# A change to a kernel

A Trainium2 kernel in raw Bass. Each change is traced through the code before it is run; then its result is given, and at the end why.

## The inputs

From the reference program:

~~~python
kernel_name = 'mk_conv_preact_d2_conv_nchw48_2c24cf'
~~~

The reference program's inputs, by name, type and shape:

~~~text
x: float32 [2, 48, 512, 512]
L0_conv_qkv_w: float32 [144, 48, 1, 1]
L0_conv_dw_w: float32 [144, 1, 3, 3]
L0_conv_proj_w: float32 [48, 48, 1, 1]
L0_conv_temperature: float32 [8, 1, 1]
L1_conv_down_w: float32 [48, 48, 5]
L1_conv_down_b: float32 [48]
L1_conv_right_w: float32 [48, 48, 5]
L1_conv_right_b: float32 [48]
L1_conv_left_w: float32 [48, 48, 5]
L1_conv_left_b: float32 [48]
~~~

## The kernel

This version passes the check below. Parts that the changes do not touch are left out, as marked.

~~~python
from contextlib import ExitStack
import concourse.bass as bass
from concourse import mybir
F32 = mybir.dt.float32
F32R = mybir.dt.float32r
ALU = mybir.AluOpType
ACT = mybir.ActivationFunctionType
AX = mybir.AxisListType
B, C, H, W = 2, 48, 512, 512
HEADS = 8
HC = C // HEADS
N = 4
TOK = W // N
HD = HC * N * N
ODD = 64
PP = ODD + C
# ... lines 17 to 30 stand in the diff
            gstat, gsel, g112, ident, out):
    def dram(name, shape):
        return nc.dram_tensor(name, shape, F32).ap()
    v_blocks = dram("v_blocks", (B, G, HD, HEADS, NB * TOK))
    x1_scan = dram("x1_scan", (G, PP, T, B, W2))
    x1_rows = dram("x1_rows", (B, G, PP, NP, W))
    d_rows = dram("d_rows", (G, PP, T, B, W2))
    u_cols = dram("u_cols", (G, PP, B, H // 2, T))
    r_cols = dram("r_cols", (G, PP, T, B, H // 2))
    l_cols = dram("l_cols", (G, PP, B, H // 2, T))
    with ExitStack() as whole:
        def sem(name):
# ... lines 43 to 66 stand in the diff
        steps_sems = [[sem(f"{name}{b}") for b in range(B)] for name in ("conv_done", "low_done", "rough_ready", "hi_ready",
                                                                  "state_done", "lo_ready")]
        scan(nc, sem, steps_sems, "down", down_w, down_b, x1_scan, d_rows, gn1_scale, gn1_bias)
        scan(nc, sem, steps_sems, "up", down_w, down_b, d_rows, u_cols, None, None)
        scan(nc, sem, steps_sems, "right", right_w, right_b, u_cols, r_cols, None, None)
        scan(nc, sem, steps_sems, "left", left_w, left_b, r_cols, l_cols, None, None)
        final_sum(nc, sem, x1_rows, l_cols, out)
def inverse_root(nc, link, out, value, root):
    link(nc.vector.reciprocal(out, root))
    link(nc.vector.tensor_tensor(out, out, value, ALU.mult))
# ... lines 77 to 88 stand in the diff
            return ctx.enter_context(nc.sbuf_tensor(name, shape, F32))
        xs = sb("xs", [BC, 2, CH])
# ... lines 91 to 112 stand in the diff
                sp.dma_start(xs[:, 0], xv[:, 0]).then_inc(chunk[0], 16)
                sp.dma_start(xs[:, 1], xv[:, 1]).then_inc(chunk[1], 16)
                sp.dma_start(gstat_sb[:], gstat).then_inc(params, 16)
                sp.dma_start(gsel_sb[:], gsel).then_inc(params, 16)
# ... lines 117 to 136 stand in the diff
                        for j in range(PER):
                            last = nc.vector.bn_stats(stats[:, bass.ds((2 * i + s) * PER + j, 1), :],
                                                      xs[:, s, j * FM:(j + 1) * FM])
                        last.then_inc(chunk_used[s], 1)
                n = [0]
                def link(ins):
                    n[0] += 1
                    ins.then_inc(dv_step, 1)
                    v.wait_ge(dv_step, n[0])
                v.wait_ge(chunk_used[1], NCH // 2)
                link(nc.vector.bn_aggr(mv[:], stats[:]))
                nc.vector.tensor_copy(diff[:], mv[:, 0:1]).then_inc(mean_ready, 1)
                v.wait_ge(group_mean, 1)
                link(nc.vector.tensor_tensor(diff[:], mv[:, 0:1], ps_mean[:, 0:1], ALU.subtract))
# ... lines 151 to 173 stand in the diff
                nc.scalar.activation(root[:], var[:], ACT.Sqrt).then_inc(root_ready, 1)
            @block.tensor
            def _(pe):
                pe.wait_ge(params, 16 * NPARAM)
# ... lines 178 to 206 stand in the diff
        sumsq = sb("sumsq", [TOK, B, HQ, HD])
        ones = sb("ones", [TOK, HD])
        gram_sb = sb("gram_sb", [HD, B, HEADS, HD])
        with ExitStack() as inner:
            def sbi(name, shape, dt=F32):
# ... lines 212 to 220 stand in the diff
            sq = sbi("sq", [TOK, HQ * HD])
            zero_row = sbi("zero_row", [TOK, 512])
            conv_ps = psum("conv_ps", [TOK, 2, N, 256])
            gram_ps = psum("gram_ps", [HD, 2, 512])
            vt_ps = psum("vt_ps", [HD, HEADS, TOK])
            tiles_clear, zero_ready, sums_clear = sem("tiles_clear"), sem("zero_ready"), sem("sums_clear")
# ... lines 227 to 270 stand in the diff
                            act.wait_ge(v_stored[b][half], 16 * g)
                        act.wait_ge(vt_done[b], n + 1)
                        nc.scalar.copy(v_out[:, half, :, i % 2, :], vt_ps[:]).then_inc(vt_moved[b], 1)
                        if i % 2:
                            act.wait_ge(vt_moved[b], n + 1)
# ... lines 276 to 291 stand in the diff
                                    act.wait_ge(vt_done[b], n - 1)
                                act.wait_ge(conv_done[b], N * n + dy + 1)
                                move(nc.scalar.copy, i % 2, dy).then_inc(act_moved[b], 1)
# ... lines 295 to 317 stand in the diff
                def _(pe):
                    def gram_block(b, n, slot):
                        pe.wait_ge(act_moved[b], 2 * n + 2)
                        pe.wait_ge(dve_moved[b], 2 * n + 2)
                        for h in range(HEADS):
                            last = nc.tensor.matmul(gram_ps[:, h // 4, (h % 4) * HD:(h % 4 + 1) * HD],
                                                    flat(qk[:, slot, 2 * h]), flat(qk[:, slot, 2 * h + 1]),
                                                    start=False, stop=False, skip_group_check=True)
                        last.then_inc(gram_done[b], 1)
                    def v_transposes(b, n, slot):
# ... lines 328 to 437 stand in the diff
def softmax(nc, sem, sumsq, ones, gram_sb, temp, eye, attT):
    HQ = 2 * HEADS
    with ExitStack() as ctx:
        def sb(name, shape):
            return ctx.enter_context(nc.sbuf_tensor(name, shape, F32))
        temp_sb = sb("temp_sb", [HD, HEADS])
        rnorm = sb("rnorm", [HD, B, HQ])
        norm2 = sb("norm2", [HD, HQ])
        norm = sb("norm", [HD, HQ])
# ... lines 447 to 449 left out
        top = sb("top", [HD, HEADS])
        total = sb("total", [HD, HEADS])
        ps = ctx.enter_context(nc.psum_tensor("att_ps", [HD, 2, 512], F32))
        params, norms, scaled = sem("att_params"), sem("norms"), sem("diag_ready")
# ... lines 454 to 456 left out
        with nc.Block() as block:
# ... lines 458 to 461 left out
            def _(v):
                n = [0]
                def link(ins):
                    n[0] += 1
                    ins.then_inc(step, 1)
                    v.wait_ge(step, n[0])
                v.wait_ge(params, 16)
                for b in range(B):
# ... lines 470 to 475 left out
                    for h in range(HEADS):
                        ins = nc.vector.tensor_scalar(diag[:, h], eye[0:HD, 0:HD], rnorm[:, b, 2 * h + 1:2 * h + 2], None, ALU.mult)
                    ins.then_inc(scaled, 1)
                    v.wait_ge(spread, b + 1)
                    for h in range(HEADS):
                        ins = nc.vector.tensor_scalar(att[:, h], gram_sb[:, b, h], rnorm[:, b, 2 * h:2 * h + 1], None, ALU.mult)
# ... lines 482 to 520 left out
def mix_values(nc, sem, b, x, projT, eye, attT, v_blocks, x1_scan, x1_rows, x1_stats):
    NM = N * N // 2
    NBANK = 4
    with ExitStack() as ctx:
        def sb(name, shape):
            return ctx.enter_context(nc.sbuf_tensor(f"{name}_b{b}", shape, F32))
# ... lines 527 to 535 left out
        a_ps = ctx.enter_context(nc.psum_tensor(f"a_ps{b}", [TOK, 2, 512], F32))
        t_ps = ctx.enter_context(nc.psum_tensor(f"t_ps{b}", [PP, NM, TOK], F32))
        o_ps = ctx.enter_context(nc.psum_tensor(f"o_ps{b}", [PP, NBANK, 512], F32))
        cleared, proj_in = s_("mix_cleared"), s_("proj_in")
# ... lines 540 to 626 left out
                def rows(g, s, dy):
                    act.wait_ge(summed, NM * g + 2 * dy + 2)
                    for q in range(2):
                        ins = nc.scalar.copy(
                            rows_t[ODD * (dy % 2):ODD * (dy % 2) + C, s, dy // 2:NP:2, q:W:2],
                            scan_t[ODD * q:ODD * q + C, s, dy:T:N, :])
                    ins.then_inc(rows_done, 1)
# ... lines 634 to 684 left out
                def group(g, s, first, free):
                    for i in range(NB):
                        if not first:
                            if i == 0:
                                v.wait_ge(res_landed[1 - s], 16 * (g - 1 - (1 - s)) + 32)
                                if free is not None:
                                    v.wait_ge(scan_out[1 - s], free)
                                    v.wait_ge(rows_done, N * (g - 2))
                            sums(g - 1, 1 - s, i)
# ... lines 694 to 708 left out
        var = ctx.enter_context(nc.sbuf_tensor("gn1_var", [PP, B], F32))
        mv = ctx.enter_context(nc.sbuf_tensor("gn1_mv", [PP, B, 2], F32))
        off = ctx.enter_context(nc.sbuf_tensor("gn1_off", [PP, B], F32))
        gm = ctx.enter_context(nc.sbuf_tensor("gn1_gm", [PP, B], F32))
        root = ctx.enter_context(nc.sbuf_tensor("gn1_root", [PP, B], F32))
        sum_ready, root_ready = sem("gn1_sum_ready"), sem("gn1_root_ready")
        ps = ctx.enter_context(nc.psum_tensor("gn1_ps", [PP, 2, 512], F32))
        step, mean_ready, group_mean, var_ready, group_var = (
            sem("gn1_step"), sem("gn1_mean_ready"), sem("gn1_group_mean"), sem("gn1_var_ready"), sem("gn1_group_var"))
# ... lines 718 to 721 left out
                def link(ins):
                    n[0] += 1
                    ins.then_inc(step, 1)
                    v.wait_ge(step, n[0])
# ... lines 726 to 748 left out
def scan(nc, sem, steps, way, taps, bias, src, dst, scale1, bias1):
# ... lines 750 to 753 left out
    norm = scale1 is not None
    relaid = way in ("up", "left")
    with ExitStack() as ctx:
        def sb(name, shape, dt=F32):
            return ctx.enter_context(nc.sbuf_tensor(f"{way}_{name}", shape, dt))
# ... lines 759 to 763 left out
        hi = sb("hi", [PP, B, 2, LP + 2], F32R)
        lo = sb("lo", [PP, B, LP + 2], F32R)
        w_sb = sb("taps", [PP, 3, PP])
        w_hi = sb("taps_hi", [PP, 3, PP], F32R)
        w_lo = sb("taps_lo", [PP, 3, PP], F32R)
        b_sb = sb("bias", [PP, 1])
        ring = sb("ring", [PP, RING, B, LP]) if relaid else None
        ps = ctx.enter_context(nc.psum_tensor(f"{way}_ps", [PP, B, 512], F32))
        ps_low = ctx.enter_context(nc.psum_tensor(f"{way}_ps_low", [PP, B, 512], F32))
        cleared, params, taps_ready = s_("cleared"), s_("params"), s_("taps_ready")
        loaded = [s_("loaded0"), s_("loaded1")]
        stored = [s_("stored0"), s_("stored1")]
        normed = s_("normed") if norm else None
        laid = s_("laid") if relaid else None
        conv_done, low_done, rough_ready, hi_ready, state_done, lo_ready = steps
        before_here = WAYS.index(way)
        convs0, states0 = (W - 1) * before_here, W * before_here
        LOADS = 2 if way == "up" else 1
# ... lines 782 to 991 left out
def final_sum(nc, sem, x1_rows, l_cols, out):
    with ExitStack() as ctx:
        def sb(name, shape):
            return ctx.enter_context(nc.sbuf_tensor(name, shape, F32))
# ... lines 996 to 998 left out
        landed = [sem("fin_in0"), sem("fin_in1")]
        added = sem("fin_added")
        stored = [sem("fin_stored0"), sem("fin_stored1")]
        with nc.Block() as block:
            @block.sync
            def _(sp):
                def load(g, b):
                    sp.dma_start(res[:, b], x1_rows[b, bass.ds(g, 1)].rearrange("g p h w -> (g p) h w")).then_inc(landed[b], 16)
                    sp.dma_start(lt[:, b].rearrange("p c h t -> p c (h t)"),
                                 l_cols[:, :, b, bass.ds(NP * g, NP)].rearrange("c p h t -> p c (h t)")).then_inc(landed[b], 16)
# ... lines 1009 to 1016 left out
                def group(g, first):
                    for b in range(B):
                        v.wait_ge(landed[b], 32 * g + 32)
                        if not first:
                            v.wait_ge(stored[b], 32 * g)
                        nc.vector.tensor_tensor(o_t[:, b].rearrange("p h (c t) -> p h c t", t=T),
                                                res[:, b].rearrange("p h (c t) -> p h c t", t=T),
                                                lt[:, b].rearrange("p c h t -> p h c t"), ALU.add).then_inc(added, 1)
# ... lines 1025 to 1028 left out
            def _(act):
                with act.Fori(0, G) as g:
                    for b in range(B):
                        act.wait_ge(added, 2 * g + b + 1)
                        dst = out[b].rearrange("c (m two) w -> two c m w", two=2)
                        for r in range(2):
                            act.dma_start(dst[r, :, bass.ds(NP * g, NP)], o_t[ODD * r:ODD * r + C, b]).then_inc(stored[b], 16)
                for b in range(B):
                    act.wait_ge(stored[b], 32 * G)
def constants():
    import numpy as np
    parts = 128 // (B * 16)
# ... lines 1041 to 1052 stand in the diff
def kernel(**inputs):
    import numpy as np
    import concourse.bacc as bacc
    from concourse.bass_utils import run_bass_kernel_spmd as run
    a = {k: np.asarray(v) for k, v in inputs.items()}
    qkv = a["L0_conv_qkv_w"].reshape(3, HEADS, HC, C)
    dw = a["L0_conv_dw_w"].reshape(3, HEADS, HC, 3, 3)[..., ::-1]
    arrays = {
        "x": a["x"],
        "wqkv": np.concatenate([qkv[:2].transpose(3, 1, 0, 2).reshape(C, 2 * C), qkv[2].reshape(C, C).T], 1),
# ... lines 1063 to 1078 left out
~~~

## The check

Each version is built for the chip and then run in the instruction-level simulator with its race detector on. The run must end, and the outputs must be finite and agree with the reference within bounds. A version can fail by a data race, a semaphore race, a deadlock, NaN or inf, wrong values, a read of memory that it has not written, or a refusal by the build. The simulator fills memory that was never written with NaN and refuses most reads of bytes that still belong to an earlier tile. The race detector takes semaphore waits and drains, with what follows from them, as order. Queue order serves between TensorE's matmuls and transposes, except in the row-tile case below; on another engine it does not order a compute instruction's write after an earlier compute instruction's read, whatever the distance. It also counts as data races, when nothing orders them, two engines on one PSUM bank and 32-partition quadrant, reads included; two matmuls from different row tiles of one tiling mode into one bank and quadrant; and two Pool instructions in which different Q7 cores both read or both write the same 16 partitions, the cores being counted from each operand's start partition. A wait on an engine's compute instruction covers its earlier compute instructions. Most reads of SBUF or PSUM bytes last written under another tensor's name are refused, padding included.

## Change 1, to the kernel above

~~~diff
--- before.py
+++ after.py
@@ -17,14 +17,12 @@
 T = 16
 G = H // T
 NP = T // 2
-NQ = NP + 1
 NB = T // N
 W2 = W // 2
 K = 5
 GN_EPS = 1e-5
 WAYS = ("down", "up", "right", "left")
 GROUP = C // 16
-CFG = 4
 def flat(ap):
     return ap.rearrange("p a b -> p (a b)")
 def program(nc, x, wqkv, dwqkv, projT, temp, down_w, down_b, right_w, right_b, left_w, left_b,
@@ -43,24 +41,21 @@
             return whole.enter_context(nc.semaphore(name))
         def keep(name, shape, dt=F32):
             return whole.enter_context(nc.sbuf_tensor(name, shape, dt))
-        w_high = keep("w_high", [PP, CFG, 3, 3 * C], F32R)
-        w_low = keep("w_low", [PP, CFG, 3, 3 * C], F32R)
-        gn0_scale = keep("gn0_scale", [PP, B])
-        gn0_bias = keep("gn0_bias", [PP, B])
-        top_scale = keep("top_scale", [PP, B, G])
-        top_bias = keep("top_bias", [PP, B, G])
-        end_scale = keep("end_scale", [PP, B, G])
-        end_bias = keep("end_bias", [PP, B, G])
+        tap_high = keep("tap_high", [128, B, 3, 3 * C], F32R)
+        tap_low = keep("tap_low", [128, B, 3, 3 * C], F32R)
+        edge_high = keep("edge_high", [128, B, 2, 3 * C], F32R)
+        edge_low = keep("edge_low", [64, B, 2, 3 * C], F32R)
+        mean0 = keep("mean0", [128, 2, B])
+        negmean0 = keep("negmean0", [128, 2, B])
         attT = keep("attT", [HD, B, HEADS, HD])
         x1_stats = keep("x1_stats", [PP, B, G * NP, 6])
         gn1_scale = keep("gn1_scale", [PP, B])
         gn1_bias = keep("gn1_bias", [PP, B])
         g112_sb = keep("g112_sb", [PP, PP])
         eye = keep("eye", [TOK, TOK])
-        setup_and_stats(nc, sem, x, wqkv, dwqkv, gstat, gsel, g112, ident, w_high, w_low, g112_sb, eye,
-                        gn0_scale, gn0_bias, top_scale, top_bias, end_scale, end_bias)
-        norm0 = (gn0_scale, gn0_bias, top_scale, top_bias, end_scale, end_bias)
-        attention(nc, sem, x, w_high, w_low, norm0, temp, eye, v_blocks, attT)
+        setup_and_stats(nc, sem, x, wqkv, dwqkv, gstat, gsel, g112, ident, tap_high, tap_low, edge_high, edge_low,
+                        mean0, negmean0, g112_sb, eye)
+        attention(nc, sem, x, tap_high, tap_low, edge_high, edge_low, mean0, negmean0, temp, eye, v_blocks, attT)
         for b in range(B):
             mix_values(nc, sem, b, x, projT, eye, attT, v_blocks, x1_scan, x1_rows, x1_stats)
         combine_stats(nc, sem, x1_stats, g112_sb, gn1_scale, gn1_bias)
@@ -77,12 +72,13 @@
     link(nc.vector.tensor_tensor(out, out, root, ALU.add))
     link(nc.vector.tensor_scalar(out, out, 0.5, None, ALU.mult))
     link(nc.vector.reciprocal(out, out))
-def setup_and_stats(nc, sem, x, wqkv, dwqkv, gstat, gsel, g112, ident, w_high, w_low, g112_sb, eye,
-                    gn0_scale, gn0_bias, top_scale, top_bias, end_scale, end_bias):
+def setup_and_stats(nc, sem, x, wqkv, dwqkv, gstat, gsel, g112, ident, tap_high, tap_low, edge_high, edge_low,
+                    mean0, negmean0, g112_sb, eye):
     CH, FM = 8192, 512
     BC = 128
     NCH = B * C * H * W // BC // CH
     PER = CH // FM
+    QKV = 3 * C
     xv = x.rearrange("b c h w -> (b c h w)").rearrange("(p n f) -> p n f", p=BC, f=CH)
     with ExitStack() as ctx:
         def sb(name, shape):
@@ -91,22 +87,25 @@
         stats = sb("stats", [BC, NCH * PER, 6])
         mv = sb("mv", [BC, 2])
         diff = sb("diff", [BC, 1])
-        var = sb("var", [PP, B])
-        root = sb("root", [PP, B])
+        var = sb("var", [128, 2, B])
+        root = sb("root", [128, 2, B])
+        scale = sb("scale", [128, 2, B])
         gstat_sb = sb("gstat_sb", [BC, BC])
-        gsel_sb = sb("gsel_sb", [BC, B, PP])
-        w1 = sb("w1", [PP, 3 * C])
-        dw = sb("dw", [PP, CFG, 3, 3 * C])
-        dense = sb("dense", [PP, CFG, 3, 3 * C])
+        gsel_sb = sb("gsel_sb", [BC, 2, B, 128])
+        w1 = sb("w1", [128, 2, QKV])
+        dw = sb("dw", [128, 3, QKV])
+        dwe = sb("dwe", [128, 2, QKV])
+        tap_f = sb("tap_f", [128, B, 3, QKV])
+        edge_f = sb("edge_f", [128, B, 2, QKV])
         ps_mean = ctx.enter_context(nc.psum_tensor("ps_mean", [BC, 512], F32))
-        ps_sel = ctx.enter_context(nc.psum_tensor("ps_sel", [PP, 512], F32))
+        ps_sel = ctx.enter_context(nc.psum_tensor("ps_sel", [128, 512], F32))
         cleared, params = sem("cleared"), sem("params")
         chunk = [sem("chunk0"), sem("chunk1")]
         chunk_used = [sem("chunk_used0"), sem("chunk_used1")]
         dv_step = sem("setup_dve")
         mean_ready, group_mean, mv_ready, group_mv = sem("mean_ready"), sem("group_mean"), sem("mv_ready"), sem("group_mv")
         var_ready, root_ready = sem("var_ready"), sem("root_ready")
-        NPARAM = 4 + 2 + 6
+        NPARAM = 4 + 2 * 5 + 8 + 12
         with nc.Block() as block:
             @block.sync
             def _(sp):
@@ -117,20 +116,24 @@
                 sp.dma_start(g112_sb[:], g112).then_inc(params, 16)
                 sp.dma_start(eye[:], ident).then_inc(params, 16)
                 sp.wait_ge(cleared, 1)
-                for r in range(2):
-                    half = slice(ODD * r, ODD * r + C)
-                    sp.dma_start(w1[half, :], wqkv).then_inc(params, 16)
-                for cfg, r, ty in ((0, 0, 0), (0, 1, 1), (1, 0, 2), (2, 1, 0), (3, 0, 1), (3, 1, 2)):
-                    half = slice(ODD * r, ODD * r + C)
-                    sp.dma_start(dw[half, cfg], dwqkv[ty].unsqueeze(0).broadcast_to([C, 3, 3 * C])).then_inc(params, 16)
+                for at, ch, n, ty in ((0, 0, 32, 0), (32, 0, 32, 1), (64, 0, 32, 2), (96, 32, 16, 0), (112, 32, 16, 1)):
+                    sp.dma_start(w1[at:at + n, 0], wqkv[ch:ch + n]).then_inc(params, 16)
+                    sp.dma_start(dw[at:at + n], dwqkv[ty].unsqueeze(0).broadcast_to([n, 3, QKV])).then_inc(params, 16)
+                for half in range(2):
+                    for k in range(4):
+                        at = 64 * half + 16 * k
+                        sp.dma_start(w1[at:at + 16, 1], wqkv[32:C]).then_inc(params, 16)
+                        for d in range(2):
+                            if 0 <= d - k + 2 < 3:
+                                sp.dma_start(dwe[at:at + 16, d],
+                                             dwqkv[2, d - k + 2].unsqueeze(0).broadcast_to([16, QKV])).then_inc(params, 16)
                 with sp.Fori(1, NCH // 2) as i:
                     for s in range(2):
                         sp.wait_ge(chunk_used[s], i)
                         sp.dma_start(xs[:, s], xv[:, bass.ds(2 * i + s, 1)]).then_inc(chunk[s], 16)
             @block.vector
             def _(v):
-                nc.vector.memset(w1[:], 0.0)
-                nc.vector.memset(dw[:], 0.0).then_inc(cleared, 1)
+                nc.vector.memset(dwe[:], 0.0).then_inc(cleared, 1)
                 with v.Fori(0, NCH // 2) as i:
                     for s in range(2):
                         v.wait_ge(chunk[s], 16 * i + 16)
@@ -151,23 +154,26 @@
                 link(nc.vector.tensor_tensor(diff[:], diff[:], diff[:], ALU.mult))
                 nc.vector.tensor_tensor(mv[:, 1:2], mv[:, 1:2], diff[:], ALU.add).then_inc(mv_ready, 1)
                 v.wait_ge(group_mv, 1)
-                sel = ps_sel[:, 0:2 * B].rearrange("p (b two) -> p b two", two=2)
-                nc.vector.tensor_scalar(var[:], sel[:, :, 1], GN_EPS, None, ALU.add).then_inc(var_ready, 1)
+                sel = ps_sel[:, 0:4 * B].rearrange("p (l b two) -> p l b two", l=2, two=2)
+                nc.vector.tensor_scalar(var[:], sel[:, :, :, 1], GN_EPS, None, ALU.add).then_inc(var_ready, 1)
+                link(nc.vector.tensor_copy(mean0[:], sel[:, :, :, 0]))
+                link(nc.vector.tensor_scalar(negmean0[:], mean0[:], -1.0, None, ALU.mult))
                 v.wait_ge(root_ready, 1)
-                inverse_root(nc, link, gn0_scale[:], var[:], root[:])
-                link(nc.vector.scalar_tensor_tensor(gn0_bias[:], sel[:, :, 0], -1.0, gn0_scale[:], ALU.mult, ALU.mult))
-                for src, top, end in ((gn0_scale, top_scale, end_scale), (gn0_bias, top_bias, end_bias)):
-                    for tab in (top, end):
-                        link(nc.vector.tensor_copy(tab[:], src[:].unsqueeze(2).broadcast_to([PP, B, G])))
-                    nc.vector.memset(top[0:C, :, 0], 0.0)
-                    link(nc.vector.memset(end[ODD:PP, :, G - 1], 0.0))
+                inverse_root(nc, link, scale[:], var[:], root[:])
                 v.wait_ge(params, 16 * NPARAM)
-                for cfg in range(CFG):
-                    for tx in range(3):
-                        ins = nc.vector.tensor_tensor(dense[:, cfg, tx], dw[:, cfg, tx], w1[:], ALU.mult)
+                for tx in range(3):
+                    ins = nc.vector.tensor_tensor(dw[:, tx], dw[:, tx], w1[:, 0], ALU.mult)
+                for d in range(2):
+                    ins = nc.vector.tensor_tensor(dwe[:, d], dwe[:, d], w1[:, 1], ALU.mult)
                 link(ins)
-                link(nc.vector.tensor_copy(w_high[:], dense[:]))
-                link(nc.vector.tensor_tensor(w_low[:], dense[:], w_high[:], ALU.subtract))
+                for b in range(B):
+                    nc.vector.tensor_scalar(tap_f[:, b], dw[:], scale[:, 0, b:b + 1], None, ALU.mult)
+                    ins = nc.vector.tensor_scalar(edge_f[:, b], dwe[:], scale[:, 1, b:b + 1], None, ALU.mult)
+                link(ins)
+                nc.vector.tensor_copy(tap_high[:], tap_f[:])
+                link(nc.vector.tensor_copy(edge_high[:], edge_f[:]))
+                nc.vector.tensor_tensor(tap_low[:], tap_f[:], tap_high[:], ALU.subtract)
+                link(nc.vector.tensor_tensor(edge_low[:], edge_f[0:64], edge_high[0:64], ALU.subtract))
             @block.scalar
             def _(act):
                 act.wait_ge(var_ready, 1)
@@ -178,29 +184,15 @@
                 pe.wait_ge(mean_ready, 1)
                 nc.tensor.matmul(ps_mean[:, 0:1], gstat_sb[:], diff[:], start=True, stop=True).then_inc(group_mean, 1)
                 pe.wait_ge(mv_ready, 1)
-                for b in range(B):
-                    last = nc.tensor.matmul(ps_sel[:, 2 * b:2 * b + 2], gsel_sb[:, b], mv[:], start=True, stop=True)
+                for k in range(2 * B):
+                    last = nc.tensor.matmul(ps_sel[:, 2 * k:2 * k + 2], gsel_sb[:, k // B, k % B], mv[:], start=True, stop=True)
                 last.then_inc(group_mv, 1)
-def load_pairs(eng, x, b, dst, g, landed, top=False, end=False):
-    rows = x[b].rearrange("c (m two) w -> two c m w", two=2)
-    a = 1 if top else 0
-    e = NQ - 1 if end else NQ
-    if top or end:
-        eng.dma_start(dst[0:C, a:NQ], rows[1, :, NP * g - 1 + a:NP * g - 1 + NQ]).then_inc(landed, 16)
-        eng.dma_start(dst[ODD:PP, 0:e], rows[0, :, NP * g:NP * g + e]).then_inc(landed, 16)
-    else:
-        eng.dma_start(dst[0:C, :], rows[1, :, bass.ds(NP * g - 1, NQ)]).then_inc(landed, 16)
-        eng.dma_start(dst[ODD:PP, :], rows[0, :, bass.ds(NP * g, NQ)]).then_inc(landed, 16)
-def norm_factors(norm0, b, g, q):
-    gn0_scale, gn0_bias, top_scale, top_bias, end_scale, end_bias = norm0
-    if q == 0:
-        return top_scale[:, b, bass.ds(g, 1)], top_bias[:, b, bass.ds(g, 1)]
-    if q == NQ - 1:
-        return end_scale[:, b, bass.ds(g, 1)], end_bias[:, b, bass.ds(g, 1)]
-    return gn0_scale[:, b:b + 1], gn0_bias[:, b:b + 1]
-def attention(nc, sem, x, w_high, w_low, norm0, temp, eye, v_blocks, attT):
+def attention(nc, sem, x, tap_high, tap_low, edge_high, edge_low, mean0, negmean0, temp, eye, v_blocks, attT):
     HQ = 2 * HEADS
     QKV = 3 * C
+    NT = NB * G
+    CASTS = N + 2
+    EDGE = 64
     with ExitStack() as ctx:
         def sb(name, shape, dt=F32):
             return ctx.enter_context(nc.sbuf_tensor(name, shape, dt))
@@ -212,9 +204,11 @@
                 return inner.enter_context(nc.sbuf_tensor(name, shape, dt))
             def psum(name, shape):
                 return inner.enter_context(nc.psum_tensor(name, shape, F32))
-            raw = sbi("raw", [PP, 2, NQ, W])
-            x_high = sbi("x_high", [PP, 2, NQ, N, TOK + 2], F32R)
-            x_low = sbi("x_low", [PP, 2, NQ, N, TOK + 2], F32R)
+            raw = sbi("raw", [128, 2, N, W])
+            raw_edge = sbi("raw_edge", [EDGE, 2, N, W])
+            x_high = sbi("x_high", [128, 2, N, N, TOK + 2], F32R)
+            x_low = sbi("x_low", [128, 2, N, N, TOK + 2], F32R)
+            x_edge = sbi("x_edge", [128, 2, 2, N, TOK], F32R)
             qk = sbi("qk", [TOK, 2, HQ, N * N, HC])
             vt = sbi("vt", [TOK, 2, HEADS, N * N, HC])
             v_out = sbi("v_out", [HD, 2, HEADS, NB // 2, TOK])
@@ -227,44 +221,86 @@
             def per_batch(name):
                 return [sem(f"{name}_b{b}") for b in range(B)]
             raw_in = [[sem(f"qk_raw_in_b{b}_{s}") for s in range(2)] for b in range(B)]
-            normed, high_ready, low_ready = per_batch("normed"), per_batch("high_ready"), per_batch("low_ready")
+            top_filled, end_filled = per_batch("top_filled"), per_batch("end_filled")
+            high_ready, low_ready = per_batch("high_ready"), per_batch("low_ready")
             conv_done, act_moved, dve_moved = per_batch("conv_done"), per_batch("act_moved"), per_batch("dve_moved")
             gram_done, sq_ready, squared = per_batch("gram_done"), per_batch("sq_ready"), per_batch("squared")
             vt_done, vt_moved, gram_saved = per_batch("vt_done"), per_batch("vt_moved"), per_batch("gram_saved")
             v_stored = [[sem(f"v_stored_b{b}_{s}") for s in range(2)] for b in range(B)]
+            LOADS = 9
             def move(engine, slot, dy):
                 src = conv_ps[:, dy % 2]
                 engine(qk[:, slot, :, N * dy:N * dy + N, :], src[:, :, 0:2 * C].rearrange("p d (h c) -> p h d c", c=HC))
                 return engine(vt[:, slot, :, N * dy:N * dy + N, :], src[:, :, 2 * C:QKV].rearrange("p d (h c) -> p h d c", c=HC))
-            def pairs_at(slot):
-                return [q for q in (2 * slot, 2 * slot + 1) if 0 <= q < NQ]
+            def phases(tile, s, r):
+                return tile[:, s, r].rearrange("p (j m) -> p m j", m=N)
+            def edge_cols(s, m):
+                return raw_edge[:, s].rearrange("p r (j m) -> p m r j", m=N)[:, 2 * m]
             with nc.Block() as block:
                 @block.gpsimd
                 def _(pool):
                     nc.gpsimd.memset(raw[:], 0.0)
+                    nc.gpsimd.memset(raw_edge[:], 0.0)
                     nc.gpsimd.memset(x_high[:].bitcast(F32), 0.0)
                     nc.gpsimd.memset(x_low[:].bitcast(F32), 0.0).then_inc(tiles_clear, 1)
+                    pool.wait_ge(sums_clear, 1)
+                    def square(b, n, i, first):
+                        pool.wait_ge(act_moved[b], 2 * n + 2)
+                        pool.wait_ge(dve_moved[b], 2 * n + 2)
+                        if not first:
+                            pool.wait_ge(squared[b], n)
+                        all_qk = qk[:, i % 2].rearrange("p h s c -> p (h s c)")
+                        nc.gpsimd.tensor_tensor(sq[:], all_qk, all_qk, ALU.mult).then_inc(sq_ready[b], 1)
+                        pool.wait_ge(sq_ready[b], n + 1)
+                        sums = sumsq[:, b].rearrange("p h d -> p (h d)")
+                        nc.gpsimd.tensor_tensor(sums, sums, sq[:], ALU.add).then_inc(squared[b], 1)
+                    for b in range(B):
+                        for i in range(2):
+                            square(b, i, i, i == 0)
+                        with pool.Fori(1, NT // 2) as j:
+                            for i in range(2):
+                                square(b, 2 * j + i, i, False)
                 @block.sync
                 def _(sp):
+                    def load(b, n, s, top=False, end=False):
+                        def rows(shift):
+                            if top and shift < 0:
+                                return slice(1, N), slice(0, N - 1)
+                            if end and shift > 0:
+                                return slice(0, N - 1), slice(H - N + 1, H)
+                            return slice(0, N), bass.ds(N * n + shift, N)
+                        for at, ch, nch, shift in ((0, 0, 32, -1), (32, 0, 32, 0), (64, 0, 32, 1), (96, 32, 16, -1), (112, 32, 16, 0)):
+                            to, frm = rows(shift)
+                            sp.dma_start(raw[at:at + nch, s, to], x[b, ch:ch + nch, frm]).then_inc(raw_in[b][s], 16)
+                        to, frm = rows(1)
+                        for k in range(4):
+                            a, e = max(0, 1 - k), min(W, W + 1 - k)
+                            sp.dma_start(raw_edge[16 * k:16 * k + 16, s, to, a:e],
+                                         x[b, 32:C, frm, a - 1 + k:e - 1 + k]).then_inc(raw_in[b][s], 16)
                     sp.wait_ge(tiles_clear, 1)
                     for b in range(B):
-                        for s in range(2):
-                            if b:
-                                sp.wait_ge(low_ready[b - 1], G - 1 + s)
-                            load_pairs(sp, x, b, raw[:, s], s, raw_in[b][s], top=s == 0)
-                        with sp.Fori(1, G // 2 - 1) as i:
+                        sp.wait_ge(top_filled[b], 1)
+                        load(b, 0, 0, top=True)
+                        load(b, 1, 1)
+                        with sp.Fori(1, NT // 2 - 1) as i:
                             for s in range(2):
                                 sp.wait_ge(low_ready[b], 2 * i + s - 1)
-                                load_pairs(sp, x, b, raw[:, s], 2 * i + s, raw_in[b][s])
+                                load(b, 2 * i + s, s)
                         for s in range(2):
-                            sp.wait_ge(low_ready[b], G - 3 + s)
-                            load_pairs(sp, x, b, raw[:, s], G - 2 + s, raw_in[b][s], end=s == 1)
+                            sp.wait_ge(low_ready[b], NT - 3 + s)
+                            load(b, NT - 2 + s, s, end=s == 1)
                 @block.scalar
                 def _(act):
-                    def high(b, g, s, q):
-                        act.wait_ge(normed[b], NQ * g + q + 1)
-                        nc.scalar.copy(x_high[:, s, q, :, 1:TOK + 1],
-                                       raw[:, s, q].rearrange("p (j m) -> p m j", m=N)).then_inc(high_ready[b], 1)
+                    def high(b, n, s, k):
+                        if k < N:
+                            ins = nc.scalar.activation(x_high[:, s, k, :, 1:TOK + 1], phases(raw, s, k), ACT.Identity,
+                                                       bias=negmean0[:, 0, b:b + 1], scale=1.0)
+                        else:
+                            ins = nc.scalar.activation(x_edge[0:EDGE, s, k - N], edge_cols(s, k - N), ACT.Identity,
+                                                       bias=negmean0[0:EDGE, 1, b:b + 1], scale=1.0)
+                        ins.then_inc(high_ready[b], 1)
+                    def arrive(b, n, s):
+                        act.wait_ge(raw_in[b][s], 8 * LOADS * (n - s) + 16 * LOADS)
                     def v_block(b, n, g, i):
                         half = i // 2
                         if i % 2 == 0 and not (isinstance(g, int) and g == 0):
@@ -276,16 +312,23 @@
                             act.dma_start(v_blocks[b, bass.ds(g, 1), :, :, half * 2 * TOK:(half + 1) * 2 * TOK]
                                           .rearrange("g p h n -> (g p) h n"),
                                           v_out[:, half].rearrange("p h i n -> p h (i n)")).then_inc(v_stored[b][half], 16)
-                    def group(b, g, s, first, last_group=False):
+                    def group(b, g, first=False, last=False):
                         for i in range(NB):
                             n = NB * g + i
+                            s = (i + 1) % 2
+                            to_b, to_n = b, n + 1
+                            if last and i == NB - 1:
+                                to_b, to_n = b + 1, 0
                             for dy in (0, 2):
-                                if not last_group:
-                                    slot = 2 * i + dy // 2 - 1
-                                    if slot == 0 and not first:
-                                        act.wait_ge(conv_done[b], N * NB * g)
-                                    for q in pairs_at(slot):
-                                        high(b, g + 1, 1 - s, q)
+                                if to_b < B:
+                                    if dy == 0:
+                                        if last and i == NB - 2:
+                                            act.wait_ge(end_filled[b], 1)
+                                        if not (first and i == 0):
+                                            act.wait_ge(conv_done[b], N * n)
+                                        arrive(to_b, to_n, s)
+                                    for k in range(CASTS // 2 * (dy // 2), CASTS // 2 * (dy // 2 + 1)):
+                                        high(to_b, to_n, s, k)
                                 if not (first and i < 2):
                                     act.wait_ge(gram_done[b], n - 1)
                                     act.wait_ge(squared[b], n - 1)
@@ -295,23 +338,20 @@
                                 if dy == 2 and not (first and i == 0):
                                     v_block(b, n - 1, g if i else g - 1, (i - 1) % NB)
                     act.wait_ge(tiles_clear, 1)
+                    arrive(0, 0, 0)
+                    for k in range(CASTS):
+                        high(0, 0, 0, k)
                     for b in range(B):
                         if b:
-                            act.wait_ge(conv_done[b - 1], N * NB * G)
-                            act.wait_ge(gram_done[b - 1], NB * G)
-                            act.wait_ge(squared[b - 1], NB * G)
+                            act.wait_ge(gram_done[b - 1], NT)
+                            act.wait_ge(squared[b - 1], NT)
                             for s in range(2):
                                 act.wait_ge(v_stored[b - 1][s], 16 * G)
-                        for q in range(NQ):
-                            high(b, 0, 0, q)
-                        group(b, 0, 0, True)
-                        group(b, 1, 1, False)
-                        with act.Fori(1, G // 2 - 1) as i:
-                            group(b, 2 * i, 0, False)
-                            group(b, 2 * i + 1, 1, False)
-                        group(b, G - 2, 0, False)
-                        group(b, G - 1, 1, False, last_group=True)
-                        v_block(b, NB * G - 1, G - 1, NB - 1)
+                        group(b, 0, first=True)
+                        with act.Fori(1, G - 1) as g:
+                            group(b, g)
+                        group(b, G - 1, last=True)
+                        v_block(b, NT - 1, G - 1, NB - 1)
                     for s in range(2):
                         act.wait_ge(v_stored[B - 1][s], 16 * G)
                 @block.tensor
@@ -328,110 +368,118 @@
                         for h in range(HEADS):
                             last = nc.tensor.transpose(vt_ps[:, h], flat(vt[:, slot, h]), eye[:])
                         last.then_inc(vt_done[b], 1)
-                    def group(b, g, s, first):
-                        pe.wait_ge(low_ready[b], g + 1)
-                        for i in range(NB):
-                            n = NB * g + i
-                            for dy in range(N):
-                                if not (first and i == 0 and dy < 2):
-                                    if dy % 2 == 0:
-                                        pe.wait_ge(act_moved[b], 2 * n + dy // 2)
-                                    else:
-                                        pe.wait_ge(dve_moved[b], 2 * n + dy // 2)
-                                fresh = [True, True]
-                                for col, lo, hi in ((0, 0, 1), (3, 2, 3), (1, 0, 1), (1, 2, 2), (2, 1, 1), (2, 2, 3),
-                                                    (-1, 0, 0), (N, 3, 3)):
-                                    start = col // N + 1
-                                    for pair in range(2):
-                                        cfg = pair + 2 * (dy % 2)
-                                        at = (slice(None), s, 2 * i + dy // 2 + pair, col % N, slice(start, start + TOK))
-                                        taps = (slice(None), cfg, slice(lo - col + 1, hi - col + 2))
-                                        for xs, ws in ((x_high, w_high), (x_high, w_low), (x_low, w_high)):
-                                            final = col in (-1, N) and pair == 1 and xs is x_low
-                                            last = nc.tensor.matmul(conv_ps[:, dy % 2, lo:hi + 1, 0:QKV], xs[at], ws[taps],
-                                                                    start=fresh[lo // 2], stop=final, skip_group_check=True)
-                                            fresh[lo // 2] = False
-                                last.then_inc(conv_done[b], 1)
-                                if dy == 0 and not (first and i == 0):
-                                    gram_block(b, n - 1, (i - 1) % 2)
-                                    if not (first and i == 1):
-                                        pe.wait_ge(vt_moved[b], n - 1)
-                                    v_transposes(b, n - 1, (i - 1) % 2)
+                    def row(b, s, dy):
+                        fresh = [True, True]
+                        for col, lo, hi in ((0, 0, 1), (3, 2, 3), (1, 0, 1), (1, 2, 2), (2, 1, 1), (2, 2, 3),
+                                            (-1, 0, 0), (N, 3, 3)):
+                            start = col // N + 1
+                            at = (slice(None), s, dy, col % N, slice(start, start + TOK))
+                            taps = (slice(None), b, slice(lo - col + 1, hi - col + 2))
+                            for xs, ws in ((x_high, tap_high), (x_high, tap_low), (x_low, tap_high)):
+                                nc.tensor.matmul(conv_ps[:, dy % 2, lo:hi + 1, 0:QKV], xs[at], ws[taps],
+                                                 start=fresh[lo // 2], stop=False, skip_group_check=True)
+                                fresh[lo // 2] = False
+                        for m in range(2):
+                            to = conv_ps[:, dy % 2, 2 * m:2 * m + 2, 0:QKV]
+                            nc.tensor.matmul(to, x_edge[:, s, m, dy], edge_high[:, b], start=False, stop=False, skip_group_check=True)
+                            last = nc.tensor.matmul(to, x_edge[0:EDGE, s, m, dy], edge_low[:, b], start=False, stop=True,
+                                                    skip_group_check=True)
+                        last.then_inc(conv_done[b], 1)
+                    def block_of(b, n, i, fresh):
+                        pe.wait_ge(low_ready[b], n + 1)
+                        for dy in range(N):
+                            if not (fresh and i == 0 and dy < 2):
+                                if dy % 2 == 0:
+                                    pe.wait_ge(act_moved[b], 2 * n + dy // 2)
+                                else:
+                                    pe.wait_ge(dve_moved[b], 2 * n + dy // 2)
+                            row(b, i, dy)
+                            if dy == 0 and not (fresh and i == 0):
+                                gram_block(b, n - 1, 1 - i)
+                                if not (fresh and i == 1):
+                                    pe.wait_ge(vt_moved[b], n - 1)
+                                v_transposes(b, n - 1, 1 - i)
                     pe.wait_ge(zero_ready, 1)
                     for b in range(B):
                         if b:
                             pe.wait_ge(gram_saved[b - 1], 1)
-                            pe.wait_ge(act_moved[b - 1], 2 * NB * G)
-                            pe.wait_ge(dve_moved[b - 1], 2 * NB * G)
-                            pe.wait_ge(vt_moved[b - 1], NB * G)
+                            pe.wait_ge(act_moved[b - 1], 2 * NT)
+                            pe.wait_ge(dve_moved[b - 1], 2 * NT)
+                            pe.wait_ge(vt_moved[b - 1], NT)
                         for half in range(2):
                             nc.tensor.matmul(gram_ps[:, half], zero_row[:, 0:HD], zero_row[:], start=True, stop=False,
                                              skip_group_check=True)
-                        group(b, 0, 0, True)
-                        group(b, 1, 1, False)
-                        with pe.Fori(1, G // 2) as i:
-                            group(b, 2 * i, 0, False)
-                            group(b, 2 * i + 1, 1, False)
-                        gram_block(b, NB * G - 1, (NB - 1) % 2)
-                        pe.wait_ge(vt_moved[b], NB * G - 1)
-                        v_transposes(b, NB * G - 1, (NB - 1) % 2)
+                        for i in range(2):
+                            block_of(b, i, i, True)
+                        with pe.Fori(1, NT // 2) as j:
+                            for i in range(2):
+                                block_of(b, 2 * j + i, i, False)
+                        gram_block(b, NT - 1, 1)
+                        pe.wait_ge(vt_moved[b], NT - 1)
+                        v_transposes(b, NT - 1, 1)
                 @block.vector
                 def _(v):
                     nc.vector.memset(zero_row[:], 0.0).then_inc(zero_ready, 1)
                     nc.vector.memset(ones[:], 1.0)
                     nc.vector.memset(sumsq[:], 0.0).then_inc(sums_clear, 1)
-                    v.wait_ge(sums_clear, 1)
-                    def norm(b, g, s, q):
-                        scale, bias = norm_factors(norm0, b, g, q)
-                        nc.vector.tensor_scalar(raw[:, s, q], raw[:, s, q], scale, bias, ALU.mult, ALU.add).then_inc(normed[b], 1)
-                    def low(b, g, s, q):
-                        v.wait_ge(high_ready[b], NQ * g + q + 1)
-                        ins = nc.vector.tensor_tensor(x_low[:, s, q, :, 1:TOK + 1],
-                                                      raw[:, s, q].rearrange("p (j m) -> p m j", m=N),
-                                                      x_high[:, s, q, :, 1:TOK + 1], ALU.subtract)
-                        if q == NQ - 1:
+                    v.wait_ge(tiles_clear, 1)
+                    def fill_top(b):
+                        for a, e in ((0, 32), (96, 112)):
+                            nc.vector.tensor_copy(raw[a:e, 0, 0], mean0[a:e, 0, b:b + 1].broadcast_to([e - a, W]))
+                        for at in (0, W - 2):
+                            ins = nc.vector.tensor_copy(raw_edge[:, :, :, at:at + 1].rearrange("p s r one -> p (s r one)"),
+                                                        mean0[0:EDGE, 1, b:b + 1].broadcast_to([EDGE, 2 * N]))
+                        ins.then_inc(top_filled[b], 1)
+                    def fill_end(b):
+                        nc.vector.tensor_copy(raw[64:96, 1, N - 1], mean0[64:96, 0, b:b + 1].broadcast_to([32, W]))
+                        nc.vector.tensor_copy(raw_edge[:, 1, N - 1], mean0[0:EDGE, 1, b:b + 1].broadcast_to([EDGE, W])
+                                              ).then_inc(end_filled[b], 1)
+                    def low(b, n, s, k):
+                        v.wait_ge(high_ready[b], CASTS * n + k + 1)
+                        if k < N:
+                            ins = nc.vector.scalar_tensor_tensor(x_low[:, s, k, :, 1:TOK + 1], phases(raw, s, k),
+                                                                 negmean0[:, 0, b:b + 1], x_high[:, s, k, :, 1:TOK + 1],
+                                                                 ALU.add, ALU.subtract)
+                        else:
+                            ins = nc.vector.scalar_tensor_tensor(x_edge[EDGE:128, s, k - N], edge_cols(s, k - N),
+                                                                 negmean0[0:EDGE, 1, b:b + 1], x_edge[0:EDGE, s, k - N],
+                                                                 ALU.add, ALU.subtract)
+                        if k == CASTS - 1:
                             ins.then_inc(low_ready[b], 1)
-                    def group(b, g, s, first, last_group=False):
+                    def group(b, g, first=False, last=False):
                         for i in range(NB):
                             n = NB * g + i
+                            s = (i + 1) % 2
+                            to_b, to_n = b, n + 1
+                            if last and i == NB - 1:
+                                to_b, to_n = b + 1, 0
                             if not (first and i < 2):
                                 v.wait_ge(gram_done[b], n - 1)
+                                v.wait_ge(squared[b], n - 1)
                                 v.wait_ge(vt_done[b], n - 1)
                             for dy in (1, 3):
-                                slot = 2 * i + dy // 2
-                                if not last_group:
-                                    if slot == 0:
-                                        v.wait_ge(raw_in[b][1 - s], 32 if first else 16 * (g + 1 - (1 - s)) + 32)
-                                    for q in pairs_at(slot):
-                                        norm(b, g + 1, 1 - s, q)
+                                if to_b < B:
+                                    for k in range(CASTS // 2 * (dy // 2), CASTS // 2 * (dy // 2 + 1)):
+                                        low(to_b, to_n, s, k)
                                 v.wait_ge(conv_done[b], N * n + dy + 1)
                                 move(nc.vector.tensor_copy, i % 2, dy).then_inc(dve_moved[b], 1)
-                                if not last_group:
-                                    for q in pairs_at(slot - 2):
-                                        low(b, g + 1, 1 - s, q)
-                            v.wait_ge(act_moved[b], 2 * n + 2)
-                            v.wait_ge(dve_moved[b], 2 * n + 2)
-                            all_qk = qk[:, i % 2].rearrange("p h s c -> p (h s c)")
-                            nc.vector.tensor_tensor(sq[:], all_qk, all_qk, ALU.mult).then_inc(sq_ready[b], 1)
-                            v.wait_ge(sq_ready[b], n + 1)
-                            if not (first and i == 0):
-                                v.wait_ge(squared[b], n)
-                            sums = sumsq[:, b].rearrange("p h d -> p (h d)")
-                            nc.vector.tensor_tensor(sums, sums, sq[:], ALU.add).then_inc(squared[b], 1)
+                            if last and i == NB - 3:
+                                fill_end(b)
+                            if last and i == NB - 2 and b + 1 < B:
+                                fill_top(b + 1)
+                    fill_top(0)
+                    for k in range(CASTS):
+                        low(0, 0, 0, k)
                     for b in range(B):
-                        v.wait_ge(raw_in[b][0], 32)
-                        for q in range(NQ):
-                            norm(b, 0, 0, q)
-                        for q in range(NQ):
-                            low(b, 0, 0, q)
-                        group(b, 0, 0, True)
-                        group(b, 1, 1, False)
-                        with v.Fori(1, G // 2 - 1) as i:
-                            group(b, 2 * i, 0, False)
-                            group(b, 2 * i + 1, 1, False)
-                        group(b, G - 2, 0, False)
-                        group(b, G - 1, 1, False, last_group=True)
-                        v.wait_ge(gram_done[b], NB * G)
+                        if b:
+                            v.wait_ge(gram_done[b - 1], NT)
+                            v.wait_ge(squared[b - 1], NT)
+                            v.wait_ge(vt_done[b - 1], NT)
+                        group(b, 0, first=True)
+                        with v.Fori(1, G - 1) as g:
+                            group(b, g)
+                        group(b, G - 1, last=True)
+                        v.wait_ge(gram_done[b], NT)
                         nc.vector.tensor_copy(gram_sb[:, b].rearrange("p (f h) d -> p f (h d)", f=2),
                                               gram_ps[:, :, 0:4 * HD]).then_inc(gram_saved[b], 1)
         softmax(nc, sem, sumsq, ones, gram_sb, temp, eye, attT)
@@ -1041,12 +1089,15 @@
     group = np.arange(128) // parts
     same = (group[:, None] == group[None, :]).astype(np.float32) / np.float32(parts)
     chan = np.arange(B * C) // GROUP
-    gsel = np.zeros((128, B, PP), np.float32)
+    gsel = np.zeros((128, 2, B, 128), np.float32)
+    taps = np.concatenate([np.arange(32)] * 3 + [np.arange(32, C)] * 2)
+    edge = np.concatenate([np.arange(32, C)] * 8)
     g112 = np.zeros((PP, PP), np.float32)
+    for lay, of in enumerate((taps, edge)):
+        for b in range(B):
+            gsel[:, lay, b] = (group[:, None] == chan[None, b * C + of]) / np.float32(parts)
     own = (chan[:C, None] == chan[None, :C]).astype(np.float32) / np.float32(GROUP)
     for r in range(2):
-        for b in range(B):
-            gsel[:, b, ODD * r:ODD * r + C] = (group[:, None] == chan[None, b * C:(b + 1) * C]) / np.float32(parts)
         for q in range(2):
             g112[ODD * r:ODD * r + C, ODD * q:ODD * q + C] = own / 2
     return {"gstat": same, "gsel": gsel, "g112": g112, "ident": np.eye(TOK, dtype=np.float32)}
~~~

### Trace

1. The diff, hunk by hunk.
- Constants: `NQ`, `CFG` go.
- `program`: `tap_high/low` [128,B,3,144], `edge_high` [128,B,2,144], `edge_low` [64,...], `mean0`, `negmean0` replace the weight and norm tables.
- Setup: new `w1`, `dw`, `dwe`, `tap_f`, `edge_f`, `scale`; `NPARAM` = 34; scale is folded into the taps.
- Attention: 4-row `raw`, `raw_edge`, `x_edge`; `load` with 9 DMAs; casts by ScalarE with a bias; `low` on VectorE; squares move to Pool; fills of padding with the mean; a row/edge matmul scheme.
- Constants: `gsel` [128,2,B,128].

2. Parameter count. The first four are gstat, gsel, g112, eye. The tap loop gives 5×2 = 10. The edge loop gives 8 `w1` loads. `dwe` loads need 0 ≤ d-k+2 < 3: k=0 gives d=0 (2), d=1 gives 3, no; k=1 gives d=0,1; k=2 gives both; k=3 gives d=1 only (0). That is 6 per half, 12 in all. The total is 34 = `4 + 2 * 5 + 8 + 12`. PE waits for all of it. `cleared` guards dwe's memset before the DMAs; `w1` and `dw` are fully covered (32·3+16·2 = 128).

3. Are the VectorE setup steps ordered? `mean0` copy is linked, then `negmean0`. `var` write increments `var_ready`. `tensor_tensor(dw[:,tx])` and `dwe` are five instructions and `link(ins)` waits on the last; a wait covers the earlier ones. `tap_f`, `edge_f` likewise. `tensor_copy(tap_high)` then linked `edge_high`; the subtractions follow, and the last is linked. In-place dw reads and writes itself elementwise. `inverse_root` uses var and root, written by ScalarE, after `root_ready`. ps_sel is read after `group_mv`; no later PE work hits that bank. Closed. ScalarE's Sqrt reads var, VectorE writes `scale`, not var. `edge_low` reads partitions 0-64 of two SBUF inputs, same quadrant start.

4. Selector matmuls: `range(2 * B)` with k//B the layout, k%B the batch; columns 2k:2k+2. `sel` rearranges 8 columns as (l b two); this agrees. Each start=True clears bits only; no accumulation follows, so nothing is lost. The moving operand mv is 2 columns.

5. SBUF space, per partition. Kept: tap 2×2×3×144×4 = 6912; edge 2×2304 = 4608 at most... `edge_high` 2·2·144·4 = 2304, `edge_low` 2304, so tap_high = 3456 each. Total 6912+4608 = 11520. attT 2·8·96·4 = 6144. x1_stats 2·256·6·4 = 12288. eye 512, g112 448. About 31 KB. Attention: sumsq 2·16·96·4 = 12288; ones 384; gram_sb 6144; raw 2·4·512·4 = 16384; raw_edge 16384; x_high 2·4·4·130·4 = 16640; x_low 16640; x_edge 2·2·4·128·4 = 8192; qk 2·16·96·4 = 12288; vt 6144; v_out 2·8·2·128·4 = 16384; sq 6144; zero_row 2048. The sum is 136064; with 31 KB it is about 167 KB, under 208 KB. Setup: xs 65536, stats 24·… NCH = 25165824/128/8192 = 24; 24·16·24 = 9216; the rest about 20 KB. It fits. PSUM: conv 2·4·256·4 = 8 KB (4 banks), gram 2, vt 8·128·4 = 4 KB (2 banks): 8 banks, unchanged.

6. Edge geometry. Edge partitions 16k hold column shift: `raw_edge[..., a:e]` from x at a-1+k, so raw_edge[col c] = x[c-1+k], for k in 0..3. `edge_cols` picks column phase 2m, giving x at 4j+2m-1+k. Output columns are 2m+d, needing tx = input − output + 1: (2m-1+k) − (2m+d) + 1 = k−d. The weight is `dwqkv[2, d-k+2]`; dw was flipped ([..., ::-1]), so index 2−tx is right. For the taps, slice(lo-col+1, hi-col+2) index = out−col+1 = 2−tx too. Consistent. Row shift 1 with ty 2; channels 32..47 with ty 2 only. Taps give ty 0,1 for those. Complete.
Bounds for k: k=0, a=1, e=512, source 0:511. k=1, a=0,e=512, source 0:512. k=2: e=511, source 1:512. k=3: e=510, source 2:512. Unwritten: k=0 column 0; k=2 column 511; k=3 columns 510, 511. Edge_cols reads columns 4j and 4j+2, so up to 510: needed pads are k=0 column 0 and k=3 column 510. `fill_top` writes column 0 and W-2 for all 64 partitions, then DMA overwrites. Loads never touch the pads, so they persist through a batch.

7. Memory order at the fills: `fill_top(0)` waits `tiles_clear`; loads wait `top_filled[0]`. fill_top(0) writes raw partitions 0-32, 96-112 slot 0 row 0 and raw_edge. The shift −1 rows are partitions 0..31 and 96..111; `to`=1..3 at top. Correct. End: shift +1 rows 64..95 and raw_edge row 3, slot 1 ((NT-1)=511 odd). raw_edge fill_end overwrites after the load, or does the load overwrite? Load with end: to = slice(0,3). Different rows, so no overlap.
x_high pads: column 0 and 129 of each phase stay 0 from memset, which is mean-subtracted padding. Matches.

8. When is `fill_end` run? At group G-1, i == NB-3 = 1 (NB=4), after n = 509. Inside i=1, low was done for to_n = n+1 = 510 (slot 0). fill_end writes slot 1 row 3, last read by high/low of block 509 (slot 1), processed during i=0 of that group: low(509) by VectorE itself. Write after read on the same VectorE: is it covered? Low(509)'s last k increments low_ready; no VectorE wait on it. But VectorE waited `conv_done[b]` ≥ N·509+dy+1, and PE waited `low_ready` ≥ 510 before conv of 509. So low(509) precedes. ScalarE's high(509) precedes via high_ready. The DMA that wrote row 3 of block 509 in slot 1: raw_in arrives to ScalarE before high. But the load for 511 writes rows 0..2 for partitions 64-95; different bytes. Good. ScalarE waits `end_filled` at `last and i == NB-2`, to_n = 511. Correct, and VectorE's low follows high_ready.

9. `fill_top(1)` at i == NB-2 = 2, n = 510, after low(511) slot 1. It writes raw slot 0 row 0 and raw_edge both slots. Slot 0 last read: low(510), confirmed via conv_done of 510 (waited in dy=1 and 3 of n=510). raw_edge slot 1: last read by low(511) with k=4,5, issued in the same iteration, dy=3, before move. Is that write-after-read ordered? low(0..5) of 511: dy=1 does k 0..2, dy=3 does k 3..5, i.e. edge reads `edge_cols(1, 0)` and `(1, 1)` at k=4, 5. The next VectorE wait is `conv_done[b] ≥ N*510+4`, then `move`, then fill_top. Conv of 510 needs low_ready ≥ 511, met by low(510), not low(511). So no wait stands between low(511, k=4,5) and fill_top's writes of `raw_edge[:, :, :, at:at+1]`, which covers s=1 and columns 0 and 510.

10. Does anything close it? low(511,k=4) reads raw_edge[:,1], columns 0,4,...; k=5 reads columns 2,6,...,510. fill_top then writes columns 0 and 510 of slot 1. Between them on VectorE come `v.wait_ge(conv_done...)` and the dy=3 move, whose increment goes to `dve_moved`; VectorE does not wait on dve_moved any more, since the squares left with `v.wait_ge(dve_moved[b], 2 * n + 2)`. Could conv row 3 of block 510 imply it? PE's row dy=3 waits `dve_moved[b] ≥ 2n + 1`: the dy=1 move of block 510, which is after low(511,k 0..2) but before k 3..5. Conv done N·n+4 follows, so k 0..2 are covered. k=4,5 are issued after the dy=1 move, so not covered. ScalarE's high reads of these columns are covered by high_ready, waited in low. Thus VectorE's own reads remain. Queue order on VectorE does not order a write after an earlier read.

11. Would the values be harmed? The data read in slot 1 columns 0/510 pads change from mean of batch 0 to batch 1 only after the reads in practice; the race detector would still report. On other partitions columns are real data. Is fill_top's write in fact overlapping? The AP `raw_edge[:, :, :, at:at+1]` spans s = 0 and 1, partitions 0..63. Overlap is exact at column 0 (k=4, m=0, j=0) and column 510 (k=5, m=1, j=127). Slot 1 reads s=(2+1)%2=1 at i=2. Confirmed.

12. Remaining places. Pool squares: `sq` write after the earlier sums read waits `squared ≥ n`; the second op waits sq_ready. For b=1, first: sq rewritten without a wait on `squared[0]`, but `act_moved[1] ≥ 2` follows ScalarE's `squared[b-1] ≥ NT`; ordered. Waits on ScalarE (x_edge slot reuse via `conv_done N*n`) and low of x_low follow high_ready. For the batch boundary, to_b=1 highs wait `conv_done[0] ≥ N*511`, covering slot 0. Loads for b=1 slot 1 follow top_filled, issued after low(511) but its completion is also not waited: the same gap touches `load(b,1,1)`. Top_filled is an increment of a later VectorE instruction, covering earlier ones, so it closes.
Raw_in: 8·9·(n−s)+144 gives 144 at n=0 and 1, and 288 at n=2. Right. Deadlock: the b=1 block 0 cast occurs during block 511, with top_filled set earlier in 510. No cycle.
Matmul legality: `x_edge[0:EDGE]` with 64 rows against 128-row matmuls into one bank starts at row 0; those are queue-ordered, though 64 versus 128 row tiles differ in mode, not two tiles of one mode.

13. Forecast: the riskiest point is the write of `fill_top(1)` after reads by `low(511, k=4,5)` with no wait between. It is structural and on every schedule, so a data race should be reported on `raw_edge`; nothing earlier in the run looked faulty.

Verdict before the run: it fails with a data race (chance of passing: 14 in 100).

### Result

The version failed with a data race.

~~~text
RaceCondition: Single-core race (core 0)
WRITE(raw_edge) without proper synchronization with prior op READ(raw_edge) which is DVE instruction #1693, but this WRITE is only synchronized with DVE instructions through #1691.
Prior Instruction I-3078 : DVE TensorScalarPtr wait:S[high_ready_b0]>=767 out=[dt.float32r@x_edge_set+132096:[[2048, 64], [1, 512]]] in=[dt.float32@raw_edge_set+2048:[[4096, 64], [4, 512]], dt.float32@negmean0_set+2:[[4, 64], [1, 1]], dt.float32r@x_edge_set+1024:[[2048, 64], [1, 512]]] op0=AluOpType.add reverse0=False op1=AluOpType.subtract reverse1=False apply_transpose=False is_tensor_scalar_addr=False is_scalar_tensor_tensor=True is_tensor_tensor_scan=False negate_second_output=False 
Current Instruction I-3086 : DVE TensorCopy out=[dt.float32@raw_edge_set:[[4096, 64], [512, 8]]] in=[dt.float32@mean0_set+3:[[4, 64], [0, 8]]] 
~~~

## Trying a fix

Steps 9 and 10 found it. With `NT` = 128, their block 511 is block 127: `high_ready_b0` >= 767 is 6 * 127 + 4 + 1, so k=4. Prior #1693 is that read; coverage ends at #1691. VectorE must wait for `low_ready[b]` at `n + 2`, covering k=4 and k=5, before `fill_top(b + 1)`.

~~~diff
--- before.py
+++ after.py
@@ -467,4 +467,5 @@
                                 fill_end(b)
                             if last and i == NB - 2 and b + 1 < B:
+                                v.wait_ge(low_ready[b], n + 2)
                                 fill_top(b + 1)
                     fill_top(0)
~~~

At n = 126 the wait asks for 128, the count raised by `low` of block 127 at k=5. It covers both edge reads, and ScalarE's reads precede them through `high_ready`. The increment is issued earlier by VectorE itself, so no deadlock or extra count arises. `fill_end` is already behind `conv_done` of block 125. What remains is a second fault at the batch boundary or in the numbers that the race hid; nothing printed shows one. Chance of passing: 86 in 100.

The patched version passed the check.

The pass confirms that waiting for `low_ready[b]` at 128 puts the two edge reads before `fill_top(1)`; the patched version was not run on a chip. It cures the race that the check reports and keeps the whole change. It runs once, at the batch boundary. `fill_end` needs no such wait, and no other place shows the gap.

## Why change 1 failed

The deciding rule is the check's: queue order on VectorE does not order a write after an earlier read. Before the change there was no `fill_top`, and each block ended with VectorE waiting for `dve_moved[b]` at `2 * n + 2` before its squares. The change moved the squares and that wait to Pool and added the fill.

On a chip, not run: the Trainium skill's vector-engine model holds a VectorE instruction whose output quadrant differs from the last. The move starts at partition 0 after k = 5's output at 64, so it waits for both reads. By that model only the checker objects.

The trace in hindsight. Steps 9 and 10 decided it, and their order argument holds.

False numbers:
- Step 7, "(NT-1)=511": NT is 4·32 = 128, so 127, still odd.
- Step 8, "n = 509", "510", "low_ready ≥ 510" and "511": 125, 126, 126 and 127. Its block 509 is block 125.
- Steps 9 and 10, "n = 510", "low(511)", "low_ready ≥ 511": 126, 127 and 127.
- Step 12, "N*511": 4·127; its "low(511)", "block 511" and "510" are 127, 127 and 126.
- Step 13, "low(511, k=4,5)": block 127.
- Step 5, "the rest about 20 KB": 12,412 bytes.

Slots, parity and the order argument are unaffected. `fill_end` went unreported in both runs, in line with step 8. The patched version passed, so no second fault lay behind the first. The deciding steps 9 and 10 rest on printed lines; step 6's check of the tap index also rests on how `dwqkv` is built, which is left out.

To carry over. When work with its same-engine waits moves off an engine other than TensorE, check each later write of that engine against its own earlier reads of the same bytes: find the latest instruction that some wait or drain covers, directly or through another engine, and see whether the reads come after it.
